# A change to a kernel

A Trainium2 kernel in Tile for eight cores. Each change is traced through the code before it is run; then its result is given, and at the end why.

## The inputs

From the reference program:

~~~python
kernel_name = 'mk_adaln_d1_jaxref_r8_4a8789'
_drawn_inputs = setup_float32
def setup_float32(seed: int=0):
    np.random.seed(seed)
    _w = jnp.asarray
    def _L0_attn_setup():
        import jax, jax.numpy as jnp
        import numpy as np
        N_HEAD = 16
        key = jax.random.key(0)
        k1, k2, k3 = jax.random.split(key, 3)
        B, T, C = (4, 256, 256)
        x = jax.random.normal(k1, (B, T, C), dtype=jnp.float32)
        w_attn = jax.random.normal(k2, (C, 3 * C), dtype=jnp.float32) * (1.0 / np.sqrt(C))
        b_attn = jnp.zeros((3 * C,), dtype=jnp.float32)
        w_proj = jax.random.normal(k3, (C, C), dtype=jnp.float32) * (1.0 / np.sqrt(C))
        b_proj = jnp.zeros((C,), dtype=jnp.float32)
        return {'x': x, 'w_attn': w_attn, 'b_attn': b_attn, 'w_proj': w_proj, 'b_proj': b_proj}
    _L0_attn_in = _L0_attn_setup()
    def _L0_ffn_setup():
        import jax, jax.numpy as jnp
        import numpy as np
        GROUP_SIZE = 64
        def ternary_quant(w_fp32, g=GROUP_SIZE):
            w = w_fp32.astype(jnp.bfloat16)
            w_g = w.reshape(-1, g)
            scale = jnp.clip(jnp.mean(jnp.abs(w_g), axis=-1, keepdims=True), 1e-08, None)
            q = jnp.clip(jnp.round(w_g / scale), -1, 1)
            w_hat = (q * scale).reshape(w.shape)
            return w + jax.lax.stop_gradient(w_hat - w)
        def rms_norm(x):
            eps = jnp.finfo(x.dtype).eps.astype(jnp.float32)
            xf = x.astype(jnp.float32)
            inv = jax.lax.rsqrt(jnp.mean(xf * xf, axis=-1, keepdims=True) + eps)
            return (xf * inv).astype(x.dtype)
        key = jax.random.key(0)
        k1, k2, k3 = jax.random.split(key, 3)
        B, S, D = (2, 256, 256)
        H = 4 * D
        x = jax.random.normal(k1, (B, S, D), dtype=jnp.float32).astype(jnp.bfloat16)
        w_gate_up = jax.random.normal(k2, (2 * H, D), dtype=jnp.float32) * 0.02
        w_proj = jax.random.normal(k3, (D, H), dtype=jnp.float32) * 0.02
        return {'x': x, 'w_gate_up': w_gate_up, 'w_proj': w_proj}
    _L0_ffn_in = _L0_ffn_setup()
    _L0_c = _w((lambda *s: np.random.randn(*s).astype(np.float32) * 0.05)(4, 256))
    _L0_wmod = _w((lambda *s: np.random.randn(*s).astype(np.float32) * 0.05)(256, 6 * 256) * 256 ** (-0.5))
    _d = {'L0_attn_x': _L0_attn_in['x'], 'L0_attn_w_attn': _L0_attn_in['w_attn'], 'L0_attn_b_attn': _L0_attn_in['b_attn'], 'L0_attn_w_proj': _L0_attn_in['w_proj'], 'L0_attn_b_proj': _L0_attn_in['b_proj'], 'L0_ffn_w_gate_up': _L0_ffn_in['w_gate_up'], 'L0_ffn_w_proj': _L0_ffn_in['w_proj'], 'L0_c': _L0_c, 'L0_wmod': _L0_wmod}
    _x0 = _d['L0_attn_x']
    _d['L0_attn_x'] = jax.random.normal(jax.random.fold_in(jax.random.key(0), 1), (4, 256, 256), dtype=_x0.dtype)
    del _x0
    return _d
def setup_float32(seed=0):
    import zlib
    import numpy as np
    out = dict(_drawn_inputs(seed))
    spreads = {'L0_attn_b_attn': (0.0, 0.293), 'L0_attn_b_proj': (0.0, 0.303)}
    factors = {}
    for name, (base, spread) in spreads.items():
        noise = np.random.default_rng([zlib.crc32(name.encode()), seed]).standard_normal(out[name].shape)
        drawn = base * np.exp(spread * noise) if base else spread * noise
        out[name] = jnp.asarray(drawn.astype(out[name].dtype))
    for name, factor in factors.items():
        out[name] = (out[name] * factor).astype(out[name].dtype)
    return out
def setup_inputs():
    return {k: jnp.asarray(v).astype(jnp.bfloat16) for k, v in setup_float32(0).items()}
~~~

## The kernel

This version passes the check below.

~~~python
from contextlib import ExitStack
import numpy as np
import concourse.bass as bass
from concourse import mybir
BF = mybir.dt.bfloat16
F32 = mybir.dt.float32
ACT = mybir.ActivationFunctionType
ALU = mybir.AluOpType
AX = mybir.AxisListType
ET = mybir.EngineType
NEG = -1.0e30
MAGIC = 12582912.0
def input_shard_spec():
    b = ("core_a", "core_b")
    r = ("core_a", "core_b", "hbm")
    return {
        "L0_attn_x": (b, None, None),
        "L0_c": (b, None),
        "L0_ffn_w_gate_up": (r, None),
        "L0_ffn_w_proj": (None, r),
    }
def _consts():
    import ml_dtypes
    c = np.zeros((2, 128, 384), np.float32)
    k = np.arange(128)
    for h in range(2):
        tok = 2 * np.arange(64) + h
        m = np.where(k[None, :] <= tok[:, None], 0.0, NEG)
        c[h, :, 128:256] = np.concatenate([m, m])
        c[h, :, 256:384] = np.concatenate([m, m])
    return c.astype(ml_dtypes.bfloat16)
def kernel(tc, ins, outs):
    nc = tc.nc
    V, S, G, T, SP = nc.vector, nc.scalar, nc.gpsimd, nc.tensor, nc.sync
    cdram = nc.inline_tensor(_consts(), name="kconst")
    groups = [list(range(8))]
    with (
        tc.sbuf_pool(name="sb", bufs=1) as sb,
        tc.psum_pool(name="ps", bufs=1) as ps,
        ExitStack() as stack,
        tc.manual_schedule(engines={ET.PE, ET.Activation, ET.DVE, ET.Pool, ET.SP}),
    ):
        def bank(name, tag, shape=(128, 512), dt=F32):
            return ps.tile(list(shape), dt, name=name, tag=tag, bufs={"s1": 4, "s2": 3, "y": 1}[tag])
        LNEXP = "natural_log_exp_and_others"
        S.preload_act_table_set(LNEXP)
        xt = sb.tile([128, 2, 256], BF, name="xt")
        SP.dma_start(out=xt[:], in_=ins["L0_attn_x"][0].rearrange("(t p) n -> p t n", p=128))
        ct = sb.tile([128, 2], BF, name="ct")
        wmod = sb.tile([128, 2, 1536], BF, name="wmod")
        wm = ins["L0_wmod"].rearrange("(p k) n -> p k n", k=2)
        S.dma_start(out=ct[:], in_=ins["L0_c"][0, :].rearrange("(p k) -> p k", k=2))
        S.dma_start(out=wmod[:, :, 0:512], in_=wm[:, :, 0:512])
        wa = sb.tile([128, 2, 768], BF, name="wa")
        wf = sb.tile([128, 768], BF, name="wf")
        SP.dma_start(
            out=wf[:, 0:512].rearrange("p (k n) -> p k n", k=2),
            in_=ins["L0_ffn_w_gate_up"].rearrange("(k p) n -> p k n", p=128),
        )
        SP.dma_start(out=wa[:], in_=ins["L0_attn_w_attn"].rearrange("(k p) n -> p k n", p=128))
        ph = T.snap(T.partition_id() % 2)
        h = SP.snap(SP.partition_id() % 2)
        ones = sb.tile([128, 128], BF, name="ones")
        V.memset(ones[:], 1.0)
        bz = sb.tile([128, 128], BF, name="bz")
        V.memset(bz[:], 0.0)
        S.dma_start(out=bz[0:6, :], in_=ins["L0_attn_b_attn"].rearrange("(a n) -> a n", a=6))
        S.dma_start(out=bz[6:8, :], in_=ins["L0_attn_b_proj"].rearrange("(a n) -> a n", a=2))
        SP.dma_start(
            out=wf[:, 512:768].rearrange("p (k n) -> p k n", k=2),
            in_=ins["L0_ffn_w_proj"].rearrange("(k p) n -> p k n", p=128),
        )
        cd = cdram[bass.ds(h, 1), :, :].rearrange("a p f -> p (a f)")
        kTx = [sb.tile([128, 2, 3, 128], BF, name="kTx%d" % p) for p in range(2)]
        for p in range(2):
            o = slice(64 - 64 * p, 128 - 64 * p)
            SP.dma_start(out=kTx[p][o].rearrange("p j t k -> p j (t k)"), in_=cd[o, :].unsqueeze(1).to_broadcast([64, 2, 384]))
        SP.dma_start(out=wmod[:, :, 512:1536], in_=wm[:, :, 512:1536])
        xo = sb.tile([128, 256], BF, name="xo")
        SP.dma_start(out=xo[:], in_=ins["L0_attn_x"][0].rearrange("(q h) n -> h q n", h=2)[bass.ds(h, 1)].rearrange("a q n -> q (a n)"))
        wp = sb.tile([128, 2, 256], BF, name="wp")
        SP.dma_start(out=wp[:], in_=ins["L0_attn_w_proj"].rearrange("(k p) n -> p k n", p=128))
        vaug = sb.tile([128, 2, 16, 17], BF, name="vaug")
        V.memset(vaug[:], 1.0)
        eps1 = sb.tile([128, 1], F32, name="eps1")
        V.memset(eps1[:], 1e-5)
        eps2 = sb.tile([128, 1], F32, name="eps2")
        V.memset(eps2[:], float(np.finfo(np.float32).eps))
        ident = sb.tile([128, 128], BF, name="ident")
        G.memset(ident[:], 1.0)
        G.affine_select(out=ident[:], in_=ident[:], pattern=[[1, 128]], base=0, channel_multiplier=-1,
                        compare_op=ALU.is_equal, fill=0.0)
        hmx = [sb.tile([128, 4, 64], BF, name="hmx%d" % p) for p in range(2)]
        cc_ = sb.tile([128, 2], F32, name="cc_")
        sg_ = sb.tile([128, 3, 2], F32, name="sg_")
        for p in range(2):
            if p:
                G.tensor_scalar(out=cc_[:], in0=ct[:], scalar1=-80.0, scalar2=None, op0=ALU.max)
            a, o = slice(64 * p, 64 * p + 64), slice(64 - 64 * p, 128 - 64 * p)
            G.memset(hmx[p][:], 1.0)
            G.affine_select(out=hmx[p][a], in_=hmx[p][a], pattern=[[-16, 4], [0, 64]], base=0, channel_multiplier=1,
                            compare_op=ALU.is_ge, fill=0.0)
            G.affine_select(out=hmx[p][a], in_=hmx[p][a], pattern=[[16, 4], [0, 64]], base=15, channel_multiplier=-1,
                            compare_op=ALU.is_ge, fill=0.0)
            G.affine_select(out=hmx[p][o], in_=hmx[p][o], pattern=[[0, 4], [1, 64]], base=0, channel_multiplier=-1,
                            compare_op=ALU.is_equal, fill=0.0)
        qTx = [sb.tile([128, 2, 2, 64], BF, name="qTx%d" % p) for p in range(2)]
        for p in range(2):
            V.memset(qTx[p][:], 1.0)
        pT = sb.tile([128, 4, 4, 2, 2, 64], BF, name="pT")
        G.memset(pT[:, :, :, 1, 0, :], 0.0)
        wmine = sb.tile([128, 768], BF, name="wmine")
        wall = sb.tile([128, 8, 512], BF, name="wall")
        wlp = sb.tile([128, 8, 256], BF, name="wlp")
        mcol = sb.tile([128, 1], BF, name="mcol")
        V.memset(mcol[:], 1.0 / 1024)
        cc = stack.enter_context(tc.collective(replica_groups=groups, shared_outs=[wall[:], wlp[:]], sems=2))
        warm = bank("warm", "y")
        def fill(n, w=128, bk=None):
            for _ in range(n):
                T.matmul((bk or warm)[:, 0:w], lhsT=ones[:], rhs=ones[:].unsqueeze(1).to_broadcast([128, w // 128, 128]), start=True, stop=True)
        fill(6, 512)
        w3 = wf[:].rearrange("p (g n) -> p g n", n=64)
        asum = sb.tile([128, 12], F32, name="asum")
        scl = sb.tile([128, 12], BF, name="scl")
        rcp = sb.tile([128, 12], F32, name="rcp")
        u_ = sb.tile([128, 12, 64], BF, name="u_")
        qt = sb.tile([128, 12, 64], BF, name="qt")
        wq = sb.tile([128, 768], BF, name="wq")
        def quant_a(g0_, g1_):
            V.tensor_reduce(out=asum[:, g0_:g1_], in_=w3[:, g0_:g1_], axis=AX.X, op=ALU.add, apply_absolute_value=True)
        def quant_s(a, b):
            G.tensor_scalar(out=scl[:, a:b], in0=asum[:, a:b], scalar1=1.0 / 64, scalar2=1e-8, op0=ALU.mult, op1=ALU.max)
            G.tensor_scalar(out=rcp[:, a:b], in0=scl[:, a:b], scalar1=1.0 + 2.0 ** -20, scalar2=None, op0=ALU.mult)
        def quant_u(a, b):
            G.tensor_tensor(out=u_[:, a:b], in0=w3[:, a:b], in1=rcp[:, a:b].unsqueeze(2).to_broadcast([128, b - a, 64]), op=ALU.mult)
        def quant_b1(a, b):
            V.tensor_scalar(out=u_[:, a:b], in0=u_[:, a:b], scalar1=1.0, scalar2=-1.0, op0=ALU.min, op1=ALU.max)
        def quant_b2(a, b):
            V.tensor_scalar(out=qt[:, a:b], in0=u_[:, a:b], scalar1=MAGIC, scalar2=-MAGIC, op0=ALU.add, op1=ALU.add)
        def quant_c(a, b):
            G.tensor_tensor(out=wq[:, a * 64:b * 64].rearrange("p (g n) -> p g n", n=64), in0=qt[:, a:b],
                            in1=scl[:, a:b].unsqueeze(2).to_broadcast([128, b - a, 64]), op=ALU.mult)
        hn = sb.tile([128, 2, 256], BF, name="hn")
        st = sb.tile([128, 2, 6], F32, name="st")
        mv = sb.tile([128, 2, 2], F32, name="mv")
        lv = sb.tile([128, 2], F32, name="lv")
        rs = sb.tile([128, 2], F32, name="rs")
        sc = sb.tile([128, 2], BF, name="sc")
        V.bn_stats(out=st[:, 0, :], in_=xt[:, 0, :])
        V.bn_stats(out=st[:, 1, :], in_=xt[:, 1, :])
        for t in range(2):
            V.bn_aggr(out=mv[:, t, :], in_=st[:, t, :])
        S.activation(out=sg_[:, 0], in_=cc_[:], func=ACT.Exp, scale=-1.0)
        S.activation(out=sg_[:, 1], in_=sg_[:, 0], func=ACT.Ln, bias=1.0)
        S.activation(out=sg_[:, 2], in_=sg_[:, 1], func=ACT.Exp, scale=-1.0)
        S.activation(out=lv[:], in_=mv[:, :, 1], func=ACT.Ln, bias=eps1[:])
        S.activation(out=rs[:], in_=lv[:], func=ACT.Exp, scale=-0.5)
        V.tensor_tensor(out=sc[:], in0=sg_[:, 2], in1=ct[:], op=ALU.mult)
        quant_a(0, 4)
        for t in range(2):
            V.tensor_scalar(out=hn[:, t, :], in0=xt[:, t, :], scalar1=mv[:, t, 0:1], scalar2=rs[:, t:t + 1],
                            op0=ALU.subtract, op1=ALU.mult)
        quant_a(4, 8)
        def modcols(mps, which, col):
            for cb in range(2):
                for k in range(2):
                    o = which * 256 + cb * 128
                    T.matmul(mps[:, col + cb:col + cb + 1], lhsT=wmod[:, k, o:o + 128], rhs=sc[:, k:k + 1],
                             start=(k == 0), stop=(k == 1))
        mc = sb.tile([128, 12], F32, name="mc")
        mps = bank("mps", "s2", (128, 4))
        hT = sb.tile([128, 2, 256], BF, name="hT")
        tps = [bank("tp%d" % cb, "s2", (128, 256)) for cb in range(2)]
        bps = bank("bps", "s1", (128, 8))
        def tpmm(t):
            for cb in range(2):
                T.matmul(tps[cb][:, t * 128:(t + 1) * 128], lhsT=hn[:, t, cb * 128:(cb + 1) * 128], rhs=ident[:],
                         start=(t == 0), stop=(t == 1))
        modcols(mps, 0, 0)
        modcols(mps, 1, 2)
        S.copy(out=mc[:, 0:2], in_=mps[:, 0:2])
        S.activation(out=mc[:, 2:4], in_=mps[:, 2:4], func=ACT.Identity, bias=1.0)
        tpmm(0)
        tpmm(1)
        T.matmul(bps[:], lhsT=bz[:], rhs=ident[:, 0:8], start=True, stop=True)
        V.tensor_scalar(out=hT[:, 0, :], in0=tps[0][:], scalar1=mc[:, 2:3], scalar2=mc[:, 0:1], op0=ALU.mult, op1=ALU.add)
        S.activation(out=hT[:, 1, :], in_=tps[1][:], func=ACT.Identity, scale=mc[:, 3:4], bias=mc[:, 1:2])
        V.tensor_copy(out=mc[:, 4:12], in_=bps[:])
        quant_a(8, 12)
        quant_s(0, 12)
        bvc = sb.tile([128, 2], BF, name="bvc")
        G.tensor_copy(out=bvc[:], in_=mc[:, 8:10])
        qe = [sb.tile([128, 2, 2, 4, 64], BF, name="qe%d" % p) for p in range(2)]
        def qmm(out, J):
            for cb in range(2):
                T.matmul(out, lhsT=wa[:, cb, J * 128:(J + 1) * 128], rhs=hT[:, cb, bass.ds(ph, 128, 2)], start=(cb == 0), stop=(cb == 1))
        def kmm(out, J):
            for cb in range(2):
                T.matmul(out, lhsT=wa[:, cb, 256 + J * 128:256 + (J + 1) * 128], rhs=hT[:, cb, :], start=(cb == 0), stop=(cb == 1))
        def evac_q(u, src, e):
            J, p = u // 2, u % 2
            r = slice(64 * p, 64 * p + 64)
            out, in_, b = qTx[p][r, J].rearrange("p c q -> p (c q)"), src[r], mc[r, 4 + J:5 + J]
            if e is S:
                S.activation(out=out, in_=in_, func=ACT.Identity, bias=b)
            else:
                e.tensor_scalar(out=out, in0=in_, scalar1=b, scalar2=None, op0=ALU.add)
        def evac_k(u, src):
            J, p = u // 2, u % 2
            r = slice(64 * p, 64 * p + 64)
            S.activation(out=kTx[p][r, J, 0:2].rearrange("p t k -> p (t k)"), in_=src[r], func=ACT.Identity, bias=mc[r, 6 + J:7 + J])
            G.tensor_copy(out=kTx[p][r, J, 2], in_=kTx[p][r, J, 0])
        def expand(u, c0, c1, e):
            J, p, n = u // 2, u % 2, c1 - c0
            e.tensor_tensor(out=qe[p][:, J, c0:c1], in0=qTx[p][:, J, c0:c1].unsqueeze(2).to_broadcast([128, n, 4, 64]),
                            in1=hmx[p][:].unsqueeze(1).to_broadcast([128, n, 4, 64]), op=ALU.mult)
        qp0 = bank("qp0", "s1", (128, 128))
        kp0 = bank("kp0", "s1", (128, 256))
        qmm(qp0[:], 0)
        kmm(kp0[:], 0)
        qk1 = bank("qk1", "s2", (128, 384))
        qmm(qk1[:, 0:128], 1)
        kmm(qk1[:, 128:384], 1)
        evac_q(0, qp0[:], V)
        evac_k(0, kp0[:])
        evac_q(1, qp0[:], S)
        expand(0, 1, 2, V)
        expand(0, 0, 1, V)
        V.reciprocal(out=rcp[:], in_=rcp[:])
        quant_u(0, 8)
        evac_k(1, kp0[:])
        expand(1, 0, 2, V)
        evac_q(2, qk1[:, 0:128], S)
        evac_k(2, qk1[:, 128:384])
        quant_u(8, 12)
        vp = bank("vp", "y", (128, 2, 256))
        def vmm(t):
            for cb in range(2):
                T.matmul(vp[:, t, :], lhsT=hT[:, cb, t * 128:(t + 1) * 128], rhs=wa[:, cb, 512:768], start=(cb == 0), stop=(cb == 1))
        vmm(0)
        vmm(1)
        nm = sb.tile([128, 4, 2, 2], BF, name="nm")
        def pass1(u, between=None):
            J, par = u // 2, u % 2
            hi = bank("hi%d" % u, "s1", (128, 2, 256))
            for p in range(2):
                T.matmul(hi[:, p, :], lhsT=qe[par][:, J, 1, 2 * p:2 * p + 2, :].rearrange("p a b -> p (a b)"),
                         rhs=kTx[par][:, J, 0:2, :].rearrange("p t k -> p (t k)"), start=(p == 0), stop=(p == 1))
            if between:
                between()
            lo = bank("lo%d" % u, "s1", (128, 2, 128))
            for p in range(2):
                T.matmul(lo[:, p, :], lhsT=qe[par][:, J, 0, 2 * p:2 * p + 2, :].rearrange("p a b -> p (a b)"),
                         rhs=kTx[par][:, J, 2, :], start=(p == 0), stop=(p == 1))
            def reduce(c):
                with nc.allow_low_precision(reason="row max rounded to bf16, used alike in numerator and denominator"):
                    V.tensor_reduce(out=nm[:, u, c, :], in_=(hi if c else lo)[:], axis=AX.X, op=ALU.max, negate=True)
            return reduce
        def pass2(u, between=None):
            J, par = u // 2, u % 2
            b1 = bank("b1%d" % u, "s2", (128, 4, 64))
            T.matmul(b1[:], lhsT=kTx[par][:, J, 1, :], rhs=qe[par][:, J, 1], start=True, stop=False)
            if between:
                between()
            b0 = bank("b0%d" % u, "s2", (128, 2, 4, 64))
            T.matmul(b0[:, 1], lhsT=kTx[par][:, J, 0, :], rhs=qe[par][:, J, 1], start=True, stop=False)
            T.matmul(b0[:, 0], lhsT=kTx[par][:, J, 2, :], rhs=qe[par][:, J, 0], start=False, stop=False)
            def shift(out, c, p, stop):
                T.matmul(out[:, 2 * p:2 * p + 2, :], lhsT=nm[:, u, c, p:p + 1].to_broadcast([128, 128]), rhs=ident[:],
                         start=False, stop=stop)
            def finish():
                for p in range(2):
                    shift(b1, 1, p, p == 1)
                S.activation(out=pT[:, u, :, 1, 1, :], in_=b1[:], func=ACT.Exp, scale=0.25)
                for p in range(2):
                    shift(b0[:, 1], 1, p, False)
                for p in range(2):
                    shift(b0[:, 0], 0, p, p == 1)
                S.activation(out=pT[:, u, :, 0].rearrange("k i c q -> k c i q"), in_=b0[:], func=ACT.Exp, scale=0.25)
            return finish
        def pv(u, yp):
            for i in range(4):
                hd = 4 * u + i
                for t in range(2):
                    T.matmul(yp[:, hd % 8, :], lhsT=pT[:, u, i, t].rearrange("k c q -> k (c q)"), rhs=vaug[:, t, hd, :],
                             start=(t == 0), stop=(t == 1))
        def quant_t0():
            wtp = bank("wtp0", "s1", (128, 512), BF)
            for rb in range(2):
                for db in range(2):
                    T.transpose(wtp[:, db * 256 + rb * 128:db * 256 + (rb + 1) * 128],
                                wq[:, rb * 256 + db * 128:rb * 256 + (db + 1) * 128], ident[:])
            state["wtp0"] = wtp
        def quant_t1():
            wtp = bank("wtp1", "s1", (128, 256), BF)
            for cb in range(2):
                T.transpose(wtp[:, cb * 128:(cb + 1) * 128], wq[:, 512 + cb * 128:512 + (cb + 1) * 128], ident[:])
            S.copy(out=wmine[:, 512:768], in_=wtp[:])
        def gather_w(i):
            dst, src, sem = ((wall, wmine[:, 0:512], cc.sems[0]), (wlp, wmine[:, 512:768], cc.sems[1]))[i]
            inc = cc.remote_dma_broadcast_einops(dst[:], src, remote_sem=sem, repeat="R p f -> S p R f")
            cc.wait_inc(sem, inc, acquire=[dst[:]])
            if i:
                stack.close()
        mc2 = sb.tile([128, 4], F32, name="mc2")
        mc3 = sb.tile([128, 2], F32, name="mc3")
        gcf = sb.tile([128, 4], F32, name="gcf")
        bpga = sb.tile([128, 2], F32, name="bpga")
        ccb = sb.tile([128, 2], BF, name="ccb")
        gm = sb.tile([128, 4], F32, name="gm")
        gs = sb.tile([128, 4], F32, name="gs")
        gc = sb.tile([128, 4], BF, name="gc")
        bpg = sb.tile([128, 2], BF, name="bpg")
        grow = sb.tile([128, 512], BF, name="grow")
        wpg = sb.tile([128, 2, 256], BF, name="wpg")
        state = {}
        def gates_alloc():
            state["mps2"] = bank("mps2", "s2", (128, 4))
        def mods():
            mps3 = bank("mps3", "s2", (128, 6))
            modcols(mps3, 3, 0)
            modcols(mps3, 4, 2)
            for cb in range(2):
                for k in range(2):
                    T.matmul(mps3[:, 4 + cb:5 + cb], lhsT=wp[:, k, cb * 128:(cb + 1) * 128], rhs=bvc[:, k:k + 1],
                             start=(k == 0), stop=(k == 1))
            S.copy(out=mc3[:], in_=mps3[:, 0:2])
            S.activation(out=ccb[:], in_=mps3[:, 2:4], func=ACT.Identity, bias=1.0)
            for cb in range(2):
                S.activation(out=bpg[:, cb:cb + 1], in_=mps3[:, 4 + cb:5 + cb], func=ACT.Identity, scale=gcf[:, cb:cb + 1],
                             bias=bpga[:, cb:cb + 1])
        def gates_a():
            mps2 = state["mps2"]
            modcols(mps2, 2, 0)
            modcols(mps2, 5, 2)
        def gates_m():
            mps2 = state["mps2"]
            S.copy(out=mc2[:], in_=mps2[:])
        def gates_b():
            g = mc2[:]
            G.tensor_scalar(out=gs[:], in0=g, scalar1=0.0, scalar2=0.5, op0=ALU.is_ge, op1=ALU.subtract)
            G.tensor_tensor(out=gm[:], in0=g, in1=gs[:], op=ALU.mult)
            G.tensor_scalar(out=gm[:], in0=gm[:], scalar1=0.125, scalar2=4.0, op0=ALU.max, op1=ALU.mult)
            G.tensor_tensor(out=gcf[:], in0=gm[:], in1=gs[:], op=ALU.mult)
            G.tensor_copy(out=gc[:], in_=gcf[:])
        def gates_c(g):
            if g == 0:
                state["gps"] = bank("gps", "s1")
            gps = state["gps"]
            for i in (2 * g, 2 * g + 1):
                T.matmul(gps[:, i * 128:(i + 1) * 128], lhsT=gc[:, i:i + 1].to_broadcast([128, 128]), rhs=ident[:],
                         start=True, stop=True)
        def gates_d(g):
            o, i = grow[:, g * 256:g * 256 + 256], state["gps"][:, g * 256:g * 256 + 256]
            V.tensor_copy(out=o, in_=i)
            if g == 0:
                for cb in range(2):
                    G.tensor_tensor(out=wpg[:, cb, :], in0=wp[:, cb, :], in1=grow[:, 0:256], op=ALU.mult)
        red = pass1(0)
        red(1)
        red(0)
        evac_q(3, qk1[:, 0:128], S)
        evac_k(3, qk1[:, 128:384])
        red = pass1(1, lambda: pass2(0)())
        S.copy(out=vaug[:, :, :, 0:16], in_=vp[:].rearrange("p t (h d) -> p t h d", d=16))
        expand(2, 0, 2, V)
        red(1)
        quant_b1(0, 8)
        red(0)
        quant_b2(0, 8)
        quant_c(0, 8)
        expand(3, 0, 2, V)
        red = pass1(2)
        gates_alloc()
        gates_a()
        red(1)
        red(0)
        gates_m()
        gates_b()
        G.tensor_tensor(out=bpga[:], in0=mc[:, 10:12], in1=gcf[:, 0:2], op=ALU.mult)
        pass2(1)()
        dsb = sb.tile([128, 2, 128], BF, name="dsb")
        def dsb_mm(cb):
            G.tensor_scalar(out=dsb[:, cb, :], in0=ident[:], scalar1=mc3[:, cb:cb + 1], scalar2=None, op0=ALU.mult)
        ypa = bank("ypa", "y", (128, 8, 17))
        red = pass1(3)
        red(1)
        pv(0, ypa)
        red(0)
        pass2(2)()
        yn = sb.tile([128, 256], BF, name="yn")
        yT = sb.tile([128, 2, 128], BF, name="yT")
        rc = sb.tile([128, 2, 8], F32, name="rc")
        def recip(half, yp):
            V.reciprocal(out=rc[:, half, :], in_=yp[:, :, 16])
        def norm(half, yp):
            V.tensor_tensor(out=yn[:, half * 128:(half + 1) * 128].rearrange("p (h d) -> p h d", d=16), in0=yp[:, :, 0:16],
                            in1=rc[:, half, :].unsqueeze(2).to_broadcast([128, 8, 16]), op=ALU.mult)
        fin = pass2(3, quant_t0)
        V.tensor_copy(out=wmine[:, 0:512], in_=state["wtp0"][:])
        quant_b1(8, 12)
        gather_w(0)
        fin()
        gates_c(0)
        quant_b2(8, 12)
        gates_d(0)
        quant_c(8, 12)
        pv(1, ypa)
        recip(0, ypa)
        norm(0, ypa)
        ytp = [None, None]
        def ytrans(half):
            ytp[half] = bank("ytp%d" % half, "s2", (128, 128), BF)
            T.transpose(ytp[half][:], yn[:, half * 128:(half + 1) * 128], ident[:])
        def ycopy(half):
            V.tensor_copy(out=yT[:, half], in_=ytp[half][:])
        ypb = bank("ypb", "s1", (128, 8, 17))
        pv(2, ypb)
        mods()
        pv(3, ypb)
        ytrans(0)
        recip(1, ypb)
        norm(1, ypb)
        S.copy(out=yT[:, 0], in_=ytp[0][:])
        cbp = bank("cbp", "s2", (128, 256))
        for cb in range(2):
            T.matmul(cbp[:, cb * 128:(cb + 1) * 128], lhsT=ccb[:, cb:cb + 1].to_broadcast([128, 128]), rhs=ident[:], start=True, stop=True)
        cbrow = sb.tile([128, 256], BF, name="cbrow")
        S.copy(out=cbrow[:], in_=cbp[:])
        zp = bank("zp", "s1", (128, 256))
        T.matmul(zp[:], lhsT=ident[:], rhs=xo[:], start=True, stop=False)
        for cb in range(2):
            T.matmul(zp[:, cb * 128:(cb + 1) * 128], lhsT=bpg[:, cb:cb + 1].to_broadcast([128, 128]), rhs=ident[:], start=False, stop=False)
        ytrans(1)
        ycopy(1)
        T.matmul(zp[:], lhsT=yT[:, 0, :], rhs=wpg[:, 0, :], start=False, stop=False)
        junk = bank("junk", "y")
        T.matmul(zp[:], lhsT=yT[:, 1, :], rhs=wpg[:, 1, :], start=False, stop=True)
        fill(4, bk=junk)
        quant_t1()
        dsb_mm(0)
        dsb_mm(1)
        gather_w(1)
        gates_c(1)
        x1 = zp
        st2 = sb.tile([128, 6], F32, name="st2")
        mv2 = sb.tile([128, 2], F32, name="mv2")
        lv2 = sb.tile([128, 1], F32, name="lv2")
        rs2 = sb.tile([128, 1], F32, name="rs2")
        V.bn_stats(out=st2[:], in_=x1[:])
        V.bn_aggr(out=mv2[:], in_=st2[:])
        S.activation(out=lv2[:], in_=mv2[:, 1:2], func=ACT.Ln, bias=eps1[:])
        S.activation(out=rs2[:], in_=lv2[:], func=ACT.Exp, scale=-0.5)
        S.preload_act_table(ACT.Silu)
        h2 = sb.tile([128, 256], BF, name="h2")
        dg = sb.tile([128, 128], BF, name="dg")
        h2T = sb.tile([128, 2, 128], BF, name="h2T")
        tp2 = [bank("tp2%d" % cb, "s2", (128, 128)) for cb in range(2)]
        for cb in range(2):
            T.matmul(tp2[cb][:], lhsT=dsb[:, cb, :], rhs=ones[:], start=True, stop=False)
            fill((7, 3)[cb], bk=junk)
        V.scalar_tensor_tensor(out=h2[:], in0=x1[:], scalar=mv2[:, 0:1], in1=cbrow[:], op0=ALU.subtract, op1=ALU.mult)
        x1s = sb.tile([128, 256], F32, name="x1s")
        V.tensor_scalar(out=dg[:], in0=ident[:], scalar1=rs2[:], scalar2=None, op0=ALU.mult)
        for cb in range(2):
            T.matmul(tp2[cb][:], lhsT=h2[:, cb * 128:(cb + 1) * 128], rhs=dg[:], start=False, stop=True)
        for cb in range(2):
            V.tensor_copy(out=h2T[:, cb, :], in_=tp2[cb][:])
        V.tensor_copy(out=x1s[:], in_=x1[:])
        gates_d(1)
        fill(4, bk=junk)
        wg = wall[:]
        def wcol(db, hid):
            r, o = hid // 256, hid % 256
            return wg[:, r, db * 256 + o:db * 256 + o + 128]
        fT = sb.tile([128, 8, 128], BF, name="fT")
        sg = sb.tile([128, 8, 128], BF, name="sg")
        sq = sb.tile([128, 8, 128], BF, name="sq")
        def square(j0, j1, e):
            e.tensor_tensor(out=sq[:, j0:j1, :], in0=fT[:, j0:j1, :], in1=fT[:, j0:j1, :], op=ALU.mult)
        gps_ = [bank("gp%d" % i, "s2", (128, 2, 128)) for i in range(3)]
        gps_.append(None)
        ups_ = [None] * 4
        def gmm(ci, ten, base):
            for db in range(2):
                for j in range(2):
                    T.matmul(ten[:, j, :], lhsT=wcol(db, base + (2 * ci + j) * 128), rhs=h2T[:, db, :],
                             start=(db == 0 and j == 0), stop=(db == 1 and j == 1))
        def umm(ci, j):
            for db in range(2):
                T.matmul(up2[j][:], lhsT=wcol(db, 1024 + (2 * ci + j) * 128), rhs=h2T[:, db, :],
                         start=(db == 0), stop=(db == 1))
        def gate_act(ci):
            S.activation(out=sg[:, 2 * ci:2 * ci + 2, :], in_=gps_[ci][:], func=ACT.Silu)
        def upp_mul(ci):
            V.tensor_tensor(out=fT[:, 2 * ci:2 * ci + 2, :], in0=ups_[ci][:], in1=sg[:, 2 * ci:2 * ci + 2, :], op=ALU.mult)
        def gate(ci):
            if gps_[ci] is None:
                gps_[ci] = bank("gp%d" % ci, "s2", (128, 2, 128))
            gmm(ci, gps_[ci], 0)
            gate_act(ci)
        def upp(ci):
            ups_[ci] = bank("up%d" % ci, "s1", (128, 2, 128))
            gmm(ci, ups_[ci], 1024)
            upp_mul(ci)
        ups_[0] = bank("up0", "s1", (128, 2, 128))
        for db in range(2):
            for ten, base in ((gps_[0], 0), (ups_[0], 1024)):
                for j in range(2):
                    T.matmul(ten[:, j, :], lhsT=wcol(db, base + j * 128), rhs=h2T[:, db, :],
                             start=(db == 0 and j == 0), stop=(db == 1 and j == 1))
        gate_act(0)
        upp_mul(0)
        gate(1)
        upp(1)
        square(0, 2, V)
        square(2, 4, G)
        gate(2)
        up2 = [bank("up20", "y", (128, 128)), bank("up21", "s1", (128, 128))]
        gps_[3] = bank("gp3", "s2", (128, 2, 128))
        umm(2, 0)
        gmm(3, gps_[3], 0)
        gate_act(3)
        S.preload_act_table_set(LNEXP)
        umm(2, 1)
        for j in range(2):
            V.tensor_tensor(out=fT[:, 4 + j, :], in0=up2[j][:], in1=sg[:, 4 + j, :], op=ALU.mult)
        square(4, 5, G)
        upp(3)
        ssp = bank("ssp", "s2", (128, 1))
        fp = bank("fp", "s1", (128, 256))
        def ssm(js):
            for j in js:
                T.matmul(ssp[:], lhsT=sq[:, j, :], rhs=mcol[:], start=(j == 0), stop=(j == 7))
        def fpm(js):
            for j in js:
                T.matmul(fp[:], lhsT=fT[:, j, :], rhs=wlp[:, j, :], start=(j == 0), stop=(j == 7))
        square(5, 6, V)
        square(6, 8, V)
        fpm(range(0, 6))
        ssm(range(0, 4))
        fpm(range(6, 8))
        ssm(range(4, 8))
        li = sb.tile([128, 1], F32, name="li")
        ri = sb.tile([128, 1], F32, name="ri")
        S.activation(out=li[:], in_=ssp[:], func=ACT.Ln, bias=eps2[:])
        S.activation(out=ri[:], in_=li[:], func=ACT.Exp, scale=-0.5)
        fpg = sb.tile([128, 256], F32, name="fpg")
        ot = sb.tile([128, 256], BF, name="ot")
        V.tensor_tensor(out=fpg[:], in0=fp[:], in1=grow[:, 256:512], op=ALU.mult)
        V.scalar_tensor_tensor(out=ot[:], in0=fpg[:], scalar=ri[:], in1=x1s[:], op0=ALU.mult, op1=ALU.add)
        oall = sb.tile([128, 8, 256], BF, name="oall")
        ov = outs[0].rearrange("b (p h) c -> p b (h c)", h=2)
        edges = (0, 32, 64, 96, 128)
        pieces = [slice(a, b) for a, b in zip(edges, edges[1:])]
        with tc.collective(replica_groups=groups, shared_outs=[oall[:]], sems=4) as cc:
            for pc, sem in zip(pieces, cc.sems):
                inc = cc.remote_dma_broadcast_einops(oall[pc], ot[pc], remote_sem=sem, repeat="R p f -> S p R f")
                cc.wait_inc(sem, inc, acquire=[oall[pc]])
        for pc, e in zip(pieces, (SP, S, SP, S)):
            e.dma_start(out=ov[pc], in_=oall[pc].rearrange("p (b h) c -> p b (h c)", h=2))
~~~

## The check

Each version is built for the chip and then run in the instruction-level simulator with its race detector on. The run must end, and the outputs must be finite and agree with the reference within bounds. A version can fail by a data race, a semaphore race, a deadlock, NaN or inf, wrong values, a read of memory that it has not written, or a refusal by the build. The simulator fills memory that was never written with NaN and refuses most reads of bytes that still belong to an earlier tile. Tile gives a tile its slot at its first write; tiles of one tag take their slots in the order in which the code first writes them, while other ready work may be reordered; a deadlock over slots is found when the kernel is built. The race detector takes semaphore waits and drains, with what follows from them, as order. Queue order serves between TensorE's matmuls and transposes, except in the row-tile case below; on another engine it does not order a compute instruction's write after an earlier compute instruction's read, whatever the distance. It also counts as data races, when nothing orders them, two engines on one PSUM bank and 32-partition quadrant, reads included; two matmuls from different row tiles of one tiling mode into one bank and quadrant; and two Pool instructions in which different Q7 cores both read or both write the same 16 partitions, the cores being counted from each operand's start partition. A wait on an engine's compute instruction covers its earlier compute instructions. Most reads of SBUF or PSUM bytes last written under another tensor's name are refused, padding included.

## Change 1, to the kernel above

~~~diff
--- before.py
+++ after.py
@@ -380,9 +380,7 @@
         gates_b()
         G.tensor_tensor(out=bpga[:], in0=mc[:, 10:12], in1=gcf[:, 0:2], op=ALU.mult)
         pass2(1)()
-        dsb = sb.tile([128, 2, 128], BF, name="dsb")
-        def dsb_mm(cb):
-            G.tensor_scalar(out=dsb[:, cb, :], in0=ident[:], scalar1=mc3[:, cb:cb + 1], scalar2=None, op0=ALU.mult)
+        sbc = sb.tile([128, 2], BF, name="sbc")
         ypa = bank("ypa", "y", (128, 8, 17))
         red = pass1(3)
         red(1)
@@ -439,57 +437,66 @@
         T.matmul(zp[:], lhsT=yT[:, 1, :], rhs=wpg[:, 1, :], start=False, stop=True)
         fill(4, bk=junk)
         quant_t1()
-        dsb_mm(0)
-        dsb_mm(1)
+        G.tensor_copy(out=sbc[:], in_=mc3[:])
         gather_w(1)
         gates_c(1)
         x1 = zp
         st2 = sb.tile([128, 6], F32, name="st2")
         mv2 = sb.tile([128, 2], F32, name="mv2")
         lv2 = sb.tile([128, 1], F32, name="lv2")
-        rs2 = sb.tile([128, 1], F32, name="rs2")
+        rs2 = sb.tile([128, 1], BF, name="rs2")
         V.bn_stats(out=st2[:], in_=x1[:])
         V.bn_aggr(out=mv2[:], in_=st2[:])
         S.activation(out=lv2[:], in_=mv2[:, 1:2], func=ACT.Ln, bias=eps1[:])
         S.activation(out=rs2[:], in_=lv2[:], func=ACT.Exp, scale=-0.5)
         S.preload_act_table(ACT.Silu)
         h2 = sb.tile([128, 256], BF, name="h2")
-        dg = sb.tile([128, 128], BF, name="dg")
         h2T = sb.tile([128, 2, 128], BF, name="h2T")
-        tp2 = [bank("tp2%d" % cb, "s2", (128, 128)) for cb in range(2)]
+        h2S = sb.tile([128, 2, 128], BF, name="h2S")
+        tp2 = [bank("tp2%d" % cb, "s2", (128, 128), BF) for cb in range(2)]
         for cb in range(2):
-            T.matmul(tp2[cb][:], lhsT=dsb[:, cb, :], rhs=ones[:], start=True, stop=False)
-            fill((7, 3)[cb], bk=junk)
-        V.scalar_tensor_tensor(out=h2[:], in0=x1[:], scalar=mv2[:, 0:1], in1=cbrow[:], op0=ALU.subtract, op1=ALU.mult)
-        x1s = sb.tile([128, 256], F32, name="x1s")
-        V.tensor_scalar(out=dg[:], in0=ident[:], scalar1=rs2[:], scalar2=None, op0=ALU.mult)
-        for cb in range(2):
-            T.matmul(tp2[cb][:], lhsT=h2[:, cb * 128:(cb + 1) * 128], rhs=dg[:], start=False, stop=True)
-        for cb in range(2):
-            V.tensor_copy(out=h2T[:, cb, :], in_=tp2[cb][:])
-        V.tensor_copy(out=x1s[:], in_=x1[:])
-        gates_d(1)
-        fill(4, bk=junk)
+            hs = slice(cb * 128, cb * 128 + 128)
+            V.scalar_tensor_tensor(out=h2[:, hs], in0=x1[:, hs], scalar=mv2[:, 0:1], in1=cbrow[:, hs], op0=ALU.subtract, op1=ALU.mult)
+        fill(8, bk=junk)
         wg = wall[:]
         def wcol(db, hid):
             r, o = hid // 256, hid % 256
             return wg[:, r, db * 256 + o:db * 256 + o + 128]
+        gp0, up0 = bank("gp0", "s2", (128, 2, 128)), bank("up0", "s1", (128, 2, 128))
+        def shift(ten, base, db):
+            for j in range(2):
+                T.matmul(ten[:, j, :], lhsT=wcol(db, base + j * 128), rhs=sbc[:, db:db + 1].to_broadcast([128, 128]),
+                         start=(db == 0 and j == 0), stop=False)
+        shift(gp0, 0, 0)
+        T.transpose(tp2[0][:], h2[:, 0:128], ident[:])
+        rsp = bank("rsp", "y", (128, 128))
+        T.matmul(rsp[:], lhsT=rs2[:].to_broadcast([128, 128]), rhs=ident[:], start=True, stop=True)
+        T.transpose(tp2[1][:], h2[:, 128:256], ident[:])
+        shift(up0, 1024, 0)
+        shift(gp0, 0, 1)
+        shift(up0, 1024, 1)
+        for cb in range(2):
+            V.tensor_tensor(out=h2T[:, cb, :], in0=tp2[cb][:], in1=rsp[:], op=ALU.mult)
+        for cb in range(2):
+            V.tensor_scalar(out=h2S[:, cb, :], in0=h2T[:, cb, :], scalar1=mc3[:, cb:cb + 1], scalar2=None, op0=ALU.add)
+        x1s = sb.tile([128, 256], F32, name="x1s")
+        V.tensor_copy(out=x1s[:], in_=x1[:])
+        gates_d(1)
         fT = sb.tile([128, 8, 128], BF, name="fT")
         sg = sb.tile([128, 8, 128], BF, name="sg")
         sq = sb.tile([128, 8, 128], BF, name="sq")
         def square(j0, j1, e):
             e.tensor_tensor(out=sq[:, j0:j1, :], in0=fT[:, j0:j1, :], in1=fT[:, j0:j1, :], op=ALU.mult)
-        gps_ = [bank("gp%d" % i, "s2", (128, 2, 128)) for i in range(3)]
-        gps_.append(None)
-        ups_ = [None] * 4
+        gps_ = [gp0] + [bank("gp%d" % i, "s2", (128, 2, 128)) for i in (1, 2)] + [None]
+        ups_ = [up0] + [None] * 3
         def gmm(ci, ten, base):
             for db in range(2):
                 for j in range(2):
-                    T.matmul(ten[:, j, :], lhsT=wcol(db, base + (2 * ci + j) * 128), rhs=h2T[:, db, :],
+                    T.matmul(ten[:, j, :], lhsT=wcol(db, base + (2 * ci + j) * 128), rhs=h2S[:, db, :],
                              start=(db == 0 and j == 0), stop=(db == 1 and j == 1))
         def umm(ci, j):
             for db in range(2):
-                T.matmul(up2[j][:], lhsT=wcol(db, 1024 + (2 * ci + j) * 128), rhs=h2T[:, db, :],
+                T.matmul(up2[j][:], lhsT=wcol(db, 1024 + (2 * ci + j) * 128), rhs=h2S[:, db, :],
                          start=(db == 0), stop=(db == 1))
         def gate_act(ci):
             S.activation(out=sg[:, 2 * ci:2 * ci + 2, :], in_=gps_[ci][:], func=ACT.Silu)
@@ -504,12 +511,11 @@
             ups_[ci] = bank("up%d" % ci, "s1", (128, 2, 128))
             gmm(ci, ups_[ci], 1024)
             upp_mul(ci)
-        ups_[0] = bank("up0", "s1", (128, 2, 128))
         for db in range(2):
-            for ten, base in ((gps_[0], 0), (ups_[0], 1024)):
+            for ten, base in ((gp0, 0), (up0, 1024)):
                 for j in range(2):
                     T.matmul(ten[:, j, :], lhsT=wcol(db, base + j * 128), rhs=h2T[:, db, :],
-                             start=(db == 0 and j == 0), stop=(db == 1 and j == 1))
+                             start=False, stop=(db == 1 and j == 1))
         gate_act(0)
         upp_mul(0)
         gate(1)
~~~

### Trace

1. The diff in order:
 - `dsb` and `dsb_mm` go; `sbc` [128,2] BF is added in SBUF.
 - The two `dsb_mm` calls become `G.tensor_copy(out=sbc[:], in_=mc3[:])`.
 - `rs2` changes from F32 to BF; `dg` goes; `h2S` is added; the `tp2` banks (tag s2) become BF.
 - The `dsb` matmuls, their fills and the `dg` matmuls go. `h2` is written in two halves, then `fill(8, bk=junk)`.
 - `gp0` (s2), `up0` (s1) and `rsp` (y) are written earlier, by `shift`, two transposes and a broadcast matmul.
 - `h2T` becomes `tp2 * rsp`, and `h2S` becomes `h2T` plus a column of `mc3`. The `x1s` copy and `gates_d(1)` move after them.
 - `gmm` and `umm` read `h2S`. The first gate/up block reads `h2T` with `start=False`.

2. `sbc`: does anyone write `mc3` before the copy? `S.copy(out=mc3[:], in_=mps3[:, 0:2])` in `mods()` comes earlier, and Tile orders a tracked read after a write. Both operands are SBUF, so Pool may run the copy. It writes all of [128,2], and `shift` reads columns 0 and 1. This closes.

3. `rs2` in BF: it is written by the second ScalarE activation, and its only new reader is `lhsT=rs2[:].to_broadcast([128, 128])` against BF `ident`. With K=128, out[m,n] = sum over k of rs2[k]·ident[k,n] = rs2[n]. So each row of `rsp` holds the per-token factor along the free axis. Rounding to bf16 costs at most about 0.4 percent; the old `dg` was bf16 as well. The values are right here.

4. Algebra of the new path. `h2` half cb holds (x1-mean)·cbrow with tokens on partitions. The transpose gives channels on partitions and tokens on the free axis. Multiplying by rs2[token] gives the scaled part without shift. For chunks 1 to 3, `h2S` adds `mc3[:, cb:cb+1]`, the channel shift. For chunk 0, `shift` accumulates sum over d of wcol[d,hid]·sbc[d] for each token, and the later matmuls add wcol·h2T. The two forms agree.

5. Accumulation flags on `gp0`. The tile is 2·128 fp32 = 1 KiB, in one bank. `shift(gp0,0,0)` starts at j=0 and clears the bank's bits; j=1 has start false on clear bits and overwrites. `shift(gp0,0,1)` adds, and then the main block adds four matmuls with `start=False`, the last with stop. `up0` follows the same pattern in another bank. Could a transpose clear those bits? The Trainium skill (PSUM) says a 2-byte transpose clears its bank's bits, but `tp2[0]`, `tp2[1]`, `gp0` and `up0` are separate live tiles in separate banks, so it does not.

6. Slots for tag s2, 3 bufs. Recent first writes are `ytp0`, `cbp`, `ytp1`; then `gp0`, `tp20`, `tp21`, `gp1`, `gp2`, `gp3`, `ssp`. `gp0` can take `ytp0`'s slot, released by the `yT` copy. `tp20` waits for `cbrow`'s copy and `tp21` for `ycopy(1)`, both earlier work. `gp1` and `gp2` wait for the `h2T` reads, and `gp3` for `gate_act(0)`. No cycle.

7. Slots for tag s1, 4 bufs: `wtp0`, `gps`, `ypb`, `zp`, `wtp1`, `up0`. At `up0`'s first write `gps` and `zp` are still live, since their last reads moved later. `ypb` was finished by `norm(1, ypb)`. Suppose instead `up0` had to wait for `gps`: `gates_d(1)` follows `h2T` on VectorE, and `h2T` needs the two transposes and `rsp`. TensorE issues all three before `shift(up0, 1024, 0)`. Even that order makes progress.

8. Tag y, 1 buf: `junk`'s last write is `fill(8, bk=junk)`, before `rsp`'s matmul; no later line uses `junk`. `up20` then waits for the two `h2T` reads of `rsp`, which need nothing from chunk 2. Closes.

9. `wall` is read earlier now, by `shift`. `gather_w(0)` did `cc.wait_inc(sem, inc, acquire=[dst[:]])` on `wall` before this point, and that wait was not among the removed lines. The shorter filler changes only time.

10. Transposes: `T.transpose(tp2[0][:], h2[:, 0:128], ident[:])` writes BF from BF, 128 contiguous elements, an even count from the start of a bank. Every pair is an aligned word. VectorE may read bf16 PSUM at element alignment. Legal.

11. Operands of the new multiply: `V.tensor_tensor(out=h2T[:, cb, :], in0=tp2[cb][:], in1=rsp[:], op=ALU.mult)`. Where do the inputs live? `tp2[cb]` comes from `bank(..., "s2", ...)` and `rsp` from `bank("rsp", "y", ...)`; `bank` allocates from `ps`, the PSUM pool. So both tensor inputs are in PSUM, on cb=0 and cb=1 alike. The Trainium skill (PSUM) states that a VectorE instruction may take at most one tensor input from PSUM, and that given two the chip reads the second as zeros without an error. `rsp[:]` is [128,128], a tensor and not a [P,1] pointer scalar, so the exemption does not apply.

12. Do the other VectorE lines stay within that limit? `scalar_tensor_tensor` takes `x1` (PSUM) and `cbrow` (SBUF). `norm` takes `yp` and SBUF `rc`, `upp_mul` PSUM and `sg`, `fpg` PSUM and `grow`. The old `h2T` was a copy of one PSUM tile. The new multiply alone breaks the rule, on every schedule.

13. Consequence. If the operand rule is checked when the instruction is built, the kernel is refused there, before anything runs. If it were let through with the chip's behaviour, `h2T` would be zero, the FFN would see only the shift, and the values would be wrong. Slots, accumulation, gather order and algebra all closed, so this is the one fault. A build refusal comes first of the two and is the likelier; wrong values are the alternative.

Verdict before the run: the build refuses it (chance of passing: 6 in 100).

### Result

The version was refused by the build.

~~~text
AssertionError: tensor_tensor: in0 and in1 cannot both be in PSUM; an instruction reads at most one non-scalar input from PSUM (copy one to SBUF first)
~~~

## Trying a fix

Step 11 found this fault: the message's `in0` and `in1` are `tp2[cb]` and `rsp`, both PSUM tiles, in the `h2T` multiply. One must reach it through SBUF; copying `rsp` serves both halves with one instruction, and no other printed VectorE line has the slip.

~~~diff
--- before.py
+++ after.py
@@ -472,4 +472,6 @@
         rsp = bank("rsp", "y", (128, 128))
         T.matmul(rsp[:], lhsT=rs2[:].to_broadcast([128, 128]), rhs=ident[:], start=True, stop=True)
+        rsb = sb.tile([128, 128], BF, name="rsb")
+        V.tensor_copy(out=rsb[:], in_=rsp[:])
         T.transpose(tp2[1][:], h2[:, 128:256], ident[:])
         shift(up0, 1024, 0)
@@ -477,5 +479,5 @@
         shift(up0, 1024, 1)
         for cb in range(2):
-            V.tensor_tensor(out=h2T[:, cb, :], in0=tp2[cb][:], in1=rsp[:], op=ALU.mult)
+            V.tensor_tensor(out=h2T[:, cb, :], in0=tp2[cb][:], in1=rsb[:], op=ALU.mult)
         for cb in range(2):
             V.tensor_scalar(out=h2S[:, cb, :], in0=h2T[:, cb, :], scalar1=mc3[:, cb:cb + 1], scalar2=None, op0=ALU.add)
~~~

Each multiply now has one PSUM input and one SBUF input. The copy loses nothing, since `rsp` holds bf16 values of `rs2` times one. `rsb` adds 256 bytes per partition, and `rsp` is released by the copy, before `up20` needs tag y. The copy waits only for work that TensorE issues before `shift(up0, 1024, 0)`, so no cycle arises. The remaining risk is a second fault hidden by the refusal, in the early `gp0` and `up0` groups or their slots. Chance of passing: 86 in 100.

The patched version passed the check.

The run confirms that one copy to SBUF cures the fault, and that no second fault showed behind the refusal; the patched version was not run on a chip. The early `gp0` and `up0` groups and the unscaled `h2` are kept. Given up is the direct read of `rsp`: one more VectorE instruction now stands before the multiplies. No other printed place needs mending. The run does not test the choice of VectorE or bf16 for the copy.

## Why change 1 failed

The rule that decides is one non-scalar PSUM input per instruction; the message gives it, and the Trainium skill's PSUM page states the same limit. It is checked when the kernel is built. Before the change the per-token factor entered the matmul as `rhs=dg[:]` from SBUF, so VectorE only copied `tp2[cb]` out.

On a chip. The build refuses this version, so no program exists and nothing reaches a chip.

The trace in hindsight. The forecast was right, and step 11 decided it. No step that the verdict rests on had to be corrected. Step 1 is loose in one item: `rsp` is a new tile and not one written earlier than before, and the two transposes write `tp2`, not `gp0`, `up0` or `rsp`. The refusal settles the alternative left open in step 13: the operand rule is enforced at build, so the wrong-values branch was never reached. The failing version left the slots and flags of steps 5 to 8 untested. The patched version ran with those same groups and passed, which agrees with those steps; only the release of `rsp` differs, now resting on the copy instead of the two multiplies.

To carry over. When a VectorE instruction takes two full tensor inputs, as a multiply that replaces a scaling folded into a matmul does, trace each of them to its pool: if both come from PSUM, the instruction is refused, whereas a `[P, 1]` scalar does not count.
